# A change to a kernel

A Trainium2 kernel in Tile for eight cores. Each change is traced through the code before it is run; then its result is given, and at the end why.

## The reference

~~~python
import numpy as np
import jax
import jax.numpy as jnp
def _softmax(x, axis=-1):
    return jax.nn.softmax(x, axis=axis)
def _gelu(x):
    return jax.nn.gelu(x, approximate=True)
def _silu(x):
    return jax.nn.silu(x)
def _sigmoid(x):
    return jax.nn.sigmoid(x)
def _layernorm(x, axis=-1, eps=1e-5):
    m = jnp.mean(x, axis=axis, keepdims=True)
    v = jnp.var(x, axis=axis, keepdims=True)
    return (x - m) / jnp.sqrt(v + eps)
def _scatter_add(tgt, idx, src, axis=0):
    return tgt.at[idx].add(src)
def _segment_sum(src, seg, n):
    return jax.ops.segment_sum(src, seg, n)
kernel_name = 'mk_adj_resnorm_d1_adj_1024_871dae'
def setup_float32(seed: int = 0):
    np.random.seed(seed)
    _w = jnp.asarray
    def _rec_inputs():
        import jax
        import jax.numpy as jnp
        _gk = jax.random.key(0)
        x = -0.0002928 + 1 * jax.random.normal(jax.random.fold_in(_gk, 1), (4096, 1024), jnp.float32)
        _a = jax.random.bernoulli(jax.random.fold_in(_gk, 2), 0.00195312, (4096, 4096))
        _af = _a.astype(jnp.float32)
        adj = _af
        return x, adj
    x, adj = _rec_inputs()
    def _L0_gnn_setup():
        import jax, jax.numpy as jnp
        import numpy as np
        N = 4096
        D_IN = 1024
        H = 16
        DH = D_IN // H
        ALPHA = 0.2
        MASK_VAL = -65500.0
        key = jax.random.key(0)
        ks = jax.random.split(key, 7)
        x = jax.random.normal(ks[0], (N, D_IN), dtype=jnp.float32)
        adj = jax.random.randint(ks[1], (N, N), 0, 2).astype(jnp.float32)
        s = 1.0 / np.sqrt(D_IN)
        W_seq = jax.random.normal(ks[2], (D_IN, D_IN), dtype=jnp.float32) * s
        a1 = jax.random.normal(ks[3], (DH,), dtype=jnp.float32) / np.sqrt(DH)
        a2 = jax.random.normal(ks[4], (DH,), dtype=jnp.float32) / np.sqrt(DH)
        W_out = jax.random.normal(ks[5], (D_IN, D_IN), dtype=jnp.float32) * s
        b_out = jax.random.normal(ks[6], (D_IN,), dtype=jnp.float32) * 0.01
        return {'x': x, 'adj': adj, 'W_seq': W_seq, 'a1': a1, 'a2': a2, 'W_out': W_out, 'b_out': b_out}
    _L0_gnn_all = _L0_gnn_setup()
    _L0_gnn_in = {k: v for k, v in _L0_gnn_all.items() if k in ('W_seq', 'a1', 'a2', 'W_out', 'b_out', )}
    del _L0_gnn_all
    return {
        "x": x,
        "adj": adj,
        "L0_gnn_W_seq": _L0_gnn_in["W_seq"],
        "L0_gnn_a1": _L0_gnn_in["a1"],
        "L0_gnn_a2": _L0_gnn_in["a2"],
        "L0_gnn_W_out": _L0_gnn_in["W_out"],
        "L0_gnn_b_out": _L0_gnn_in["b_out"],
    }
def reference_float32(x, adj, L0_gnn_W_seq, L0_gnn_a1, L0_gnn_a2, L0_gnn_W_out, L0_gnn_b_out):
    import jax
    import jax.numpy as jnp
    def _L0_gnn_ref(x, adj, W_seq, a1, a2, W_out, b_out):
        import jax, jax.numpy as jnp
        import numpy as np
        N = 4096
        D_IN = 1024
        H = 16
        DH = D_IN // H
        ALPHA = 0.2
        MASK_VAL = -65500.0
        seq = (x @ W_seq).reshape(N, H, DH)
        score1 = jnp.einsum('nhd,d->hn', seq, a1)
        score2 = jnp.einsum('nhd,d->hn', seq, a2)
        scores = score1[:, :, None] + score2[:, None, :]
        scores = jax.nn.leaky_relu(scores, negative_slope=ALPHA)
        scores = scores + (1.0 - adj)[None, :, :] * MASK_VAL
        attn = jax.nn.softmax(scores, axis=-1)
        hidden = jnp.einsum('hij,jhd->ihd', attn, seq).reshape(N, D_IN)
        hidden = hidden @ W_out + b_out
        return jax.nn.elu(hidden)
    x = _layernorm(x + _L0_gnn_ref(x, adj, L0_gnn_W_seq, L0_gnn_a1, L0_gnn_a2, L0_gnn_W_out, L0_gnn_b_out), axis=-1)
    return x
_drawn_inputs = setup_float32
def setup_float32(seed=0):
    import zlib
    import numpy as np
    out = dict(_drawn_inputs(seed))
    spreads = {}
    factors = {'L0_gnn_b_out': 6.668}
    for name, (base, spread) in spreads.items():
        noise = np.random.default_rng([zlib.crc32(name.encode()), seed]).standard_normal(out[name].shape)
        drawn = base * np.exp(spread * noise) if base else spread * noise
        out[name] = jnp.asarray(drawn.astype(out[name].dtype))
    for name, factor in factors.items():
        out[name] = (out[name] * factor).astype(out[name].dtype)
    return out
def setup_inputs():
    return {k: jnp.asarray(v).astype(jnp.bfloat16) for k, v in setup_float32(0).items()}
def reference(**inputs):
    out = reference_float32(**{k: v.astype(jnp.float32) for k, v in inputs.items()})
    return jax.tree.map(lambda v: v.astype(jnp.bfloat16), out)
~~~

## The kernel

This version passes the check below.

~~~python
from collections import deque
import concourse.bass as bass
from concourse import mybir
from concourse.masks import make_identity
from concourse.replica_groups import get_cc_xor_peer_info
ALU = mybir.AluOpType
ACTF = mybir.ActivationFunctionType
AX = mybir.AxisListType
BF = mybir.dt.bfloat16
F32 = mybir.dt.float32
F16 = mybir.dt.float16
U32 = mybir.dt.uint32
U16 = mybir.dt.uint16
N, D, H, DH = 4096, 1024, 16, 64
RT = 4
ET = 9
K = 32
F = D + 2 * H
ALPHA = 0.2
GROUPS = [list(range(8))]
def input_shard_spec():
    r = ("core_a", "core_b", "hbm")
    return {"x": (r, None), "adj": (r, None)}
def _rank0_route(arm):
    rank = arm.logical % 8
    peer = get_cc_xor_peer_info(arm.logical, rank, node_id_4=arm.node_id_4)
    route = dict(pid=peer.peer_pid, routing_id=peer.peer_routing_id, dma_engine_mask=peer.peer_dma_mask)
    return rank, route
def _arrivals_at_rank0():
    return sum(bin(get_cc_xor_peer_info(r, r, node_id_4=0).peer_dma_mask).count("1") for r in range(8))
def kernel(tc, ins, outs):
    nc = tc.nc
    x, adj = ins["x"], ins["adj"]
    w_seq, w_out = ins["L0_gnn_W_seq"], ins["L0_gnn_W_out"]
    a1, a2, b_out = ins["L0_gnn_a1"], ins["L0_gnn_a2"], ins["L0_gnn_b_out"]
    out = outs[0]
    table = nc.dram_tensor("seq_table", [8, 512, F], U16)
    table_rows = table[:, :, :].flatten().rearrange("(a b) -> a b", b=F)
    lands = [nc.dram_tensor(f"land{t}", [8, 128, D], BF) for t in range(RT)]
    on0 = nc.sync.partition_id() == 0
    ET_ = mybir.EngineType
    ordered = {ET_.PE, ET_.Activation, ET_.DVE, ET_.Pool}
    with (
        tc.sbuf_pool(name="const", bufs=1) as cp,
        tc.sbuf_pool(name="work", bufs=1) as wp,
        tc.psum_pool(name="big", bufs=3) as pb,
        tc.psum_pool(name="small", bufs=2) as ps,
        tc.manual_schedule(engines=ordered),
    ):
        nc.scalar.preload_act_table_set("natural_log_exp_and_others")
        xt = [cp.tile([128, D], BF, name=f"x{t}") for t in range(RT)]
        wseq = wp.tile([128, 8, D], BF, name="wseq", tag="b16", bufs=2)
        WT = wp.tile([128, 8, 8, 128], BF, name="WT", tag="b16", bufs=2)
        ad = [wp.tile([128, N], BF, name=f"ad{t}", tag="b8", bufs=10) for t in range(RT)]
        wv = w_seq[:, :].rearrange("(k p) n -> p k n", p=128)
        def load_x(t):
            nc.sync.dma_start(out=xt[t][:], in_=x[t * 128:(t + 1) * 128, :])
        def load_adj(t):
            nc.sync.dma_start(out=ad[t][:], in_=adj[t * 128:(t + 1) * 128, :])
        acol = cp.tile([128, 2], BF, name="acol")
        load_adj(0)
        load_x(0)
        for q in range(4):
            nc.sync.dma_start(out=wseq[:, 2 * q:2 * q + 2, :], in_=wv[:, 2 * q:2 * q + 2, :])
            if q == 0:
                for i, av in enumerate((a1, a2)):
                    for hh in range(2):
                        nc.sync.dma_start(out=acol[hh * DH:(hh + 1) * DH, i:i + 1], in_=av[:].unsqueeze(1))
        for t in range(1, RT):
            load_x(t)
        for t in range(1, RT):
            load_adj(t)
        bo = cp.tile([2, D], BF, name="bo")
        nc.vector.memset(bo[:], 1.0)
        nc.scalar.dma_start(out=bo[0:1, :], in_=b_out[:].unsqueeze(0))
        ident = cp.tile([128, 128], BF, name="ident")
        make_identity(nc, ident[:])
        ablk = cp.tile([128, 2, 2], BF, name="ablk")
        nc.vector.memset(ablk[:], 0.0)
        seg_iota = cp.tile([128, 256], BF, name="seg_iota")
        nc.gpsimd.iota(seg_iota[:], [[1, 256]], base=1, channel_multiplier=0, allow_small_or_imprecise_dtypes=True)
        seg_base = cp.tile([128, 16, 8], F32, name="seg_base")
        nc.gpsimd.iota(seg_base[:], [[256, 16], [0, 8]], base=0, channel_multiplier=0, allow_small_or_imprecise_dtypes=True)
        upper = cp.tile([128, 128], BF, name="upper")
        nc.gpsimd.memset(upper[:], 1.0)
        nc.gpsimd.affine_select(out=upper[:], in_=upper[:], compare_op=ALU.is_gt, fill=0.0, base=0, pattern=[[1, 128]], channel_multiplier=-1)
        iota_e = cp.tile([128, ET * 128], F16, name="iota_e")
        nc.gpsimd.iota(iota_e[:], [[1, ET * 128]], base=0, channel_multiplier=0, allow_small_or_imprecise_dtypes=True)
        iota_k = cp.tile([128, K], F32, name="iota_k")
        nc.gpsimd.iota(iota_k[:], [[1, K]], base=0, channel_multiplier=0, allow_small_or_imprecise_dtypes=True)
        epos = cp.tile([128, ET], F32, name="epos")
        nc.gpsimd.iota(epos[:], [[128, ET]], base=0, channel_multiplier=1, allow_small_or_imprecise_dtypes=True)
        ones_r = cp.tile([2, 128], BF, name="ones_r")
        nc.vector.memset(ones_r[:], 1.0)
        ones32 = cp.tile([32, 128], F32, name="ones32")
        nc.vector.memset(ones32[:], 1.0)
        identf = cp.tile([128, 128], F32, name="identf")
        nc.vector.tensor_copy(identf[:], ident[:])
        V = cp.tile([128, RT, K + 1 + H], F32, name="V")
        mine = cp.tile([128, RT, F], U16, name="mine")
        s2v = mine[:, :, D:F].bitcast(F32)
        s2own = cp.tile([128, RT, H], F32, name="s2own")
        s2all = cp.tile([128, 8, RT, H], F32, name="s2all")
        wa = cp.tile([128, 8, 2, 8, 2], BF, name="wa")
        wout = wp.tile([128, 8, D], BF, name="wout", tag="b16", bufs=2)
        xT = [None] * RT
        def x_transpose(t):
            pt = ps.tile([128, 8, 128], BF, name="sm")
            for k in range(8):
                nc.tensor.transpose(pt[:, k, :], xt[t][:, k * 128:(k + 1) * 128], ident[:])
            xT[t] = wp.tile([128, 8, 128], BF, name=f"xT{t}")
            nc.scalar.copy(xT[t][:], pt[:])
        def fold_scores(fill):
            pwa = ps.tile([128, 8, 8, 2, 2], F32, name="sm")
            for g in range(4):
                pt = pb.tile([128, 2, 8, 128], BF, name="mm")
                for kk in range(2):
                    for c in range(8):
                        nc.tensor.transpose(pt[:, kk, c, :], wseq[:, 2 * g + kk, c * 128:(c + 1) * 128], ident[:])
                nc.scalar.copy(WT[:, 2 * g, :, :], pt[:, 0, :, :])
                nc.scalar.copy(WT[:, 2 * g + 1, :, :], pt[:, 1, :, :])
                if g:
                    fold_mm(pwa, g - 1)
            project_seq(0)
            fold_mm(pwa, 3)
            for q in range(2):
                nc.vector.tensor_copy(wa[:, :, q, :, :], pwa[:, :, :, q, :])
        def fold_mm(pwa, g):
            for k in (2 * g, 2 * g + 1):
                for c in range(8):
                    nc.tensor.matmul(pwa[:, k, c, :, :].rearrange("p a b -> p (a b)"), WT[:, k, c, :], ablk[:].rearrange("p a b -> p (a b)"), start=True, stop=True)
        def project_seq(t):
            sq = pb.tile([128, D], F32, name="mm")
            for k in range(8):
                for hf in range(2):
                    nc.tensor.matmul(sq[:, hf * 512:(hf + 1) * 512], xT[t][:, k, :], wseq[:, k, hf * 512:(hf + 1) * 512], start=(k == 0), stop=(k == 7))
            dst = mine[:, t, 0:D].bitcast(BF)
            nc.scalar.copy(dst.rearrange("p (d h) -> p h d", h=H), sq[:].rearrange("p (h d) -> p h d", h=H))
        def project_scores(t):
            sp = ps.tile([128, 2, H], F32, name="sm")
            for k in range(8):
                nc.tensor.matmul(sp[:].rearrange("p a b -> p (a b)"), xT[t][:, k, :], wa[:, k, :, :, :].rearrange("p q c b -> p (q c b)"), start=(k == 0), stop=(k == 7))
            nc.scalar.copy(s2v[:, t, :], sp[:, 1, :])
            nc.scalar.copy(s2own[:, t, :], sp[:, 1, :])
            nc.scalar.copy(V[:, t, K + 1:], sp[:, 0, :])
        st = [dict() for _ in range(RT)]
        s1e = [cp.tile([128, ET, H], F32, name=f"s1e{t}") for t in range(RT)]
        jidx = [cp.tile([128, ET], U32, name=f"ji{t}") for t in range(RT)]
        onehot = [cp.tile([128, ET, 128], BF, name=f"oh{t}") for t in range(RT)]
        def encode(t, eng, lo=0, hi=16):
            e3 = ad[t][:].rearrange("p (s c) -> p s c", s=16)[:, lo:hi, :]
            eng.tensor_tensor(e3, e3, seg_iota[:].unsqueeze(1).to_broadcast([128, hi - lo, 256]), ALU.mult)
        def segment(t, s):
            if s == 0:
                st[t]["sl"] = wp.tile([128, 16, 8], F32, name="sl", bufs=2)
            nc.vector.max(st[t]["sl"][:, s, :], ad[t][:, s * 256:(s + 1) * 256])
        def slots(t):
            sl = st[t]["sl"]
            mk = wp.tile([128, 16, 8], F32, name="mk", bufs=2)
            deg = wp.tile([128, 1], F32, name="deg", bufs=2)
            degb = wp.tile([128, 1], BF, name="degb", bufs=2)
            half = wp.tile([128, 1], F32, name="half", bufs=2)
            nc.vector.tensor_scalar(mk[:], sl[:], 0.0, None, ALU.is_gt)
            yield 1
            nc.vector.tensor_reduce(deg[:], mk[:].rearrange("p a b -> p (a b)"), AX.X, ALU.add)
            nc.vector.tensor_tensor(mk[:], mk[:], seg_base[:], ALU.mult)
            nc.vector.tensor_copy(degb[:], deg[:])
            nc.vector.tensor_tensor(sl[:], sl[:], mk[:], ALU.add)
            nc.vector.tensor_scalar(half[:], deg[:], 0.5, -0.5, ALU.mult, ALU.add)
            st[t].update(degb=degb, half=half)
            yield 1
            cur = sl[:].rearrange("p a b -> p (a b)")
            for r in range(K // 8):
                nc.vector.max(V[:, t, 8 * r:8 * r + 8], cur)
                yield 1
                if r < K // 8 - 1:
                    nx = wp.tile([128, 128], F32, name="nx", bufs=2)
                    nc.vector.match_replace(nx[:], V[:, t, 8 * r:8 * r + 8], cur, 0.0)
                    cur = nx[:]
                    yield 1
        def ranges(t):
            half = st[t]["half"]
            po = ps.tile([128, 512], F32, name="sm")
            nc.tensor.matmul(po[:, 0:1], upper[:], st[t]["degb"][:], start=True, stop=True)
            yield 1
            nmid = wp.tile([128, 1], F32, name="nmid", bufs=2)
            nc.vector.scalar_tensor_tensor(nmid[:], po[:, 0:1], -1.0, half[:], ALU.mult, ALU.subtract)
            nc.vector.tensor_copy(V[:, t, K:K + 1], po[:, 0:1])
            dist = wp.tile([128, ET * 128], F16, name="dist", bufs=2)
            nc.scalar.activation(dist[:], iota_e[:], ACTF.Abs, bias=nmid[:])
            vh = wp.tile([128, 2, K + 1 + H], BF, name="vh", bufs=2)
            yield 1
            nc.vector.tensor_copy(vh[:, 0, :], V[:, t, :])
            yield 1
            nc.vector.tensor_tensor(vh[:, 1, :], V[:, t, :], vh[:, 0, :], ALU.subtract)
            yield 3
            OT = wp.tile([128, ET, 128], BF, name="OT", bufs=2)
            nc.vector.tensor_scalar(OT[:].rearrange("p a b -> p (a b)"), dist[:], half[:], None, ALU.is_le)
            st[t].update(OT=OT, vh=vh)
        def spread(t):
            OT, vh = st[t]["OT"], st[t]["vh"]
            ev = ps.tile([128, ET, K + 1 + H], F32, name="sm")
            for e in range(ET):
                for q in range(2):
                    nc.tensor.matmul(ev[:, e, :], OT[:, e, :], vh[:, q, :], start=(q == 0), stop=(q == 1))
            pt = pb.tile([128, 2048], BF, name="mm")
            for e in range(ET):
                nc.tensor.transpose(pt[:, e * 128:(e + 1) * 128], OT[:, e, :], ident[:])
            nc.scalar.copy(s1e[t][:], ev[:, :, K + 1:])
            nc.scalar.copy(onehot[t][:].rearrange("p a b -> p (a b)"), pt[:, 0:ET * 128])
            st[t]["ev"] = ev
            yield 5
        def pick(t):
            ev = st[t]["ev"]
            ke = wp.tile([128, ET], F32, name="ke", bufs=2)
            nc.vector.tensor_tensor(ke[:], epos[:], ev[:, :, K], ALU.subtract)
            yield 1
            sel = wp.tile([128, ET, K], F32, name="sel", bufs=2)
            nc.vector.tensor_tensor(sel[:], iota_k[:].unsqueeze(1).to_broadcast([128, ET, K]), ke[:].unsqueeze(2).to_broadcast([128, ET, K]), ALU.is_equal)
            yield 1
            nc.vector.tensor_tensor(sel[:], sel[:], ev[:, :, 0:K], ALU.mult)
            yield 1
            jf = wp.tile([128, ET], F32, name="jf", bufs=2)
            nc.vector.tensor_reduce(jf[:], sel[:], AX.X, ALU.add)
            yield 1
            nc.vector.tensor_scalar(jidx[t][:], jf[:], 1.0, 0.0, ALU.subtract, ALU.max)
        mbc = cp.tile([128, 2 * H], F32, name="mbc")
        def score_range():
            mm2 = wp.tile([128, 2, H], F32, name="mm2")
            s2r = s2all[:].rearrange("p r t h -> p h (r t)")
            nc.vector.tensor_reduce(mm2[:, 1, :], s2r, AX.X, ALU.min)
            nc.vector.tensor_reduce(mm2[:, 0, :], s2r, AX.X, ALU.max)
            nc.vector.tensor_scalar(mm2[:, 1, :], mm2[:, 1, :], -1.0, None, ALU.mult)
            pm = ps.tile([32, 128], F32, name="sm")
            nc.tensor.transpose(pm[:], mm2[:].rearrange("p a b -> p (a b)"), identf[:])
            yield 3
            mx = wp.tile([32, 1], F32, name="mx")
            nc.vector.tensor_reduce(mx[:], pm[:], AX.X, ALU.max)
            yield 1
            dg = wp.tile([32, 32], F32, name="dg")
            nc.vector.tensor_scalar(dg[:], identf[0:32, 0:32], mx[:], None, ALU.mult)
            pm2 = ps.tile([128, 32], F32, name="sm")
            nc.tensor.matmul(pm2[:], ones32[:], dg[:], start=True, stop=True)
            yield 3
            nc.vector.tensor_copy(mbc[:], pm2[:])
        CH = 3
        def gathers(t):
            gs = []
            for c in range(ET // CH):
                G = wp.tile([128, CH, F], U16, name="G", tag="b8", bufs=10)
                for q in range(CH):
                    e = CH * c + q
                    nc.gpsimd.indirect_dma_start(G[:, q, :], None, table_rows, bass.IndirectOffsetOnAxis(ap=jidx[t][:, e:e + 1], axis=0), bounds_check=N - 1, oob_is_err=False)
                gs.append(G)
            st[t]["gs"] = gs
        def weigh(t):
            u = wp.tile([128, ET, H], F32, name="u", bufs=2)
            lm = wp.tile([128, ET, H], F32, name="lm", bufs=2)
            nc.vector.tensor_tensor(lm[:], s1e[t][:], mbc[:, 0:H].unsqueeze(1).to_broadcast([128, ET, H]), ALU.add)
            nc.vector.scalar_tensor_tensor(lm[:], lm[:], ALPHA, lm[:], ALU.mult, ALU.max)
            w = wp.tile([128, ET, H], BF, name="w", bufs=3)
            for c, G in enumerate(st[t]["gs"]):
                sl = slice(CH * c, CH * c + CH)
                nc.vector.tensor_tensor(u[:, sl, :], G[:, :, D:F].bitcast(F32), s1e[t][:, sl, :], ALU.add)
            nc.vector.scalar_tensor_tensor(u[:], u[:], ALPHA, u[:], ALU.mult, ALU.max)
            nc.vector.tensor_tensor(u[:], u[:], lm[:], ALU.subtract)
            nc.scalar.activation(w[:], u[:], ACTF.Exp)
            st[t]["w"] = w
        def attend(t, c):
            if c == 0:
                st[t]["acc"] = pb.tile([128, D], F32, name="mm")
                st[t]["den"] = ps.tile([128, H], F32, name="sm")
            acc, den, w, G = st[t]["acc"], st[t]["den"], st[t]["w"], st[t]["gs"][c]
            for q in range(CH):
                e = CH * c + q
                gv = G[:, q, 0:D].bitcast(BF).rearrange("p (d h) -> p d h", h=H)
                nc.vector.tensor_tensor(gv, gv, w[:, e, :].unsqueeze(1).to_broadcast([128, DH, H]), ALU.mult)
                for hf in range(2):
                    nc.tensor.matmul(acc[:, hf * 512:(hf + 1) * 512], onehot[t][:, e, :], G[:, q, hf * 512:(hf + 1) * 512].bitcast(BF), start=(e == 0), stop=(e == ET - 1))
                nc.tensor.matmul(den[:], onehot[t][:, e, :], w[:, e, :], start=(e == 0), stop=(e == ET - 1))
        def normalize(t):
            rd = wp.tile([128, H], F32, name="rd", bufs=2)
            nc.vector.tensor_scalar(rd[:], st[t]["den"][:], 1e-30, None, ALU.max)
            nc.vector.reciprocal(rd[:], rd[:])
            hid = wp.tile([128, D], BF, name="hid", bufs=2)
            nc.vector.tensor_tensor(hid[:].rearrange("p (h d) -> p d h", h=H), st[t]["acc"][:].rearrange("p (d h) -> p d h", h=H), rd[:].unsqueeze(1).to_broadcast([128, DH, H]), ALU.mult)
            pt = ps.tile([128, 8, 128], BF, name="sm")
            for k in range(8):
                nc.tensor.transpose(pt[:, k, :], hid[:, k * 128:(k + 1) * 128], ident[:])
            hT = wp.tile([128, 8, 128], BF, name="hT", bufs=2)
            nc.scalar.copy(hT[:], pt[:])
            st[t]["hT"] = hT
        def outproj(t):
            hT = st[t]["hT"]
            po = pb.tile([128, D], F32, name="mm")
            for k in range(8):
                for hf in range(2):
                    nc.tensor.matmul(po[:, hf * 512:(hf + 1) * 512], hT[:, k, :], wout[:, k, hf * 512:(hf + 1) * 512], start=(k == 0), stop=False)
            for hf in range(2):
                nc.tensor.matmul(po[:, hf * 512:(hf + 1) * 512], ones_r[:], bo[:, hf * 512:(hf + 1) * 512], start=False, stop=True)
            neg = wp.tile([128, D], F32, name="neg")
            nc.scalar.activation(neg[:], po[:], ACTF.Relu, scale=-1.0, bias=1.0)
            ex = wp.tile([128, D], BF, name="ex", bufs=2)
            nc.scalar.activation(ex[:], neg[:], ACTF.Exp, scale=-1.0)
            st[t].update(po=po, ex=ex)
        def residual(t):
            po, ex = st[t]["po"], st[t]["ex"]
            y = wp.tile([128, D], BF, name="y", bufs=2)
            nc.vector.tensor_tensor(y[:], po[:], ex[:], ALU.max)
            sm = wp.tile([128, 4], F32, name="sm4", bufs=2)
            nc.vector.scalar_tensor_tensor(y[:], y[:], 1.0, xt[t][:], ALU.mult, ALU.add, accum_out=sm[:, 0:1])
            nc.vector.tensor_scalar(sm[:, 1:2], sm[:, 0:1], -1.0 / D, None, ALU.mult)
            nc.scalar.activation(ex[:], y[:], ACTF.Square, bias=sm[:, 1:2], accum_out=sm[:, 2:3])
            st[t].update(y=y, sm4=sm)
        def layernorm(t):
            y, sm = st[t]["y"], st[t]["sm4"]
            nc.vector.tensor_scalar(sm[:, 2:3], sm[:, 2:3], 1.0 / D, 1e-5, ALU.mult, ALU.add)
            nc.scalar.activation(sm[:, 2:3], sm[:, 2:3], ACTF.Ln)
            nc.scalar.activation(sm[:, 3:4], sm[:, 2:3], ACTF.Exp, scale=-0.5)
            o = wp.tile([128, D], BF, name="o", bufs=2)
            nc.vector.tensor_scalar(o[:], y[:], sm[:, 1:2], sm[:, 3:4], ALU.add, ALU.mult)
            st[t]["o"] = o
        with tc.collective(replica_groups=GROUPS, shared_outs=[table[:, :, :], s2all[:]], sems=RT + 1) as cc:
            def send(t):
                return cc.remote_dma_broadcast_einops(table[:, t * 128:(t + 1) * 128, :], mine[:, t, :], remote_sem=cc.sems[t], repeat="R p f -> S R p f")
            fillers = deque()
            def fill(n):
                for _ in range(n):
                    if fillers:
                        fillers.popleft()()
            def run(*stages):
                for stage in stages:
                    for n in stage:
                        fill(n)
            def queue_tile(t, enc):
                if enc:
                    for lo in range(0, 16, 4):
                        fillers.append(lambda lo=lo: encode(t, nc.vector, lo, lo + 4))
                for q in range(16):
                    fillers.append(lambda q=q: segment(t, q))
            def project(t):
                project_seq(t)
                project_scores(t)
            x_transpose(0)
            queue_tile(0, True)
            fill(4)
            for hh in range(2):
                nc.vector.tensor_copy(ablk[hh * DH:(hh + 1) * DH, :, hh], acol[hh * DH:(hh + 1) * DH, :])
            fill(99)
            run(slots(0))
            fold_scores(fill)
            queue_tile(1, True)
            project_scores(0)
            inc = send(0)
            encode(2, nc.gpsimd, 0, 8)
            for t in range(1, RT):
                x_transpose(t)
            project(1)
            send(1)
            encode(2, nc.gpsimd, 8, 16)
            project(2)
            send(2)
            encode(3, nc.gpsimd, 0, 8)
            project(3)
            inc2 = cc.remote_dma_broadcast_einops(s2all[:].rearrange("p r t h -> p r (t h)"), s2own[:].rearrange("p t h -> p (t h)"), remote_sem=cc.sems[RT], repeat="R p f -> S p R f")
            send(3)
            encode(3, nc.gpsimd, 8, 16)
            fill(99)
            queue_tile(2, False)
            run(slots(1), ranges(0), spread(0), pick(0))
            fill(99)
            queue_tile(3, False)
            run(slots(2), ranges(1), spread(1), pick(1))
            fill(99)
            cc.wait_inc(cc.sems[RT], inc2, acquire=[s2all[:]])
            rng = score_range()
            fillers.extend([lambda: next(rng, None)] * 4)
            run(slots(3), ranges(2), spread(2), pick(2))
            fill(99)
            run(ranges(3), spread(3), pick(3))
            for t in range(RT):
                cc.wait_inc(cc.sems[t], inc, acquire=[table[:, t * 128:(t + 1) * 128, :]])
        arrivals = _arrivals_at_rank0()
        out_v = out[:, :].rearrange("(r t p) f -> t r p f", t=RT, p=128)
        gathers(0)
        gathers(1)
        nc.gpsimd.dma_start(out=wout[:], in_=w_out[:, :].rearrange("(k p) n -> p k n", p=128))
        with tc.collective(replica_groups=GROUPS, shared_outs=[l[:, :, :] for l in lands], sems=RT) as cc:
            def ship(t):
                for arm in tc.SwitchCoreId([mybir.EngineType.Pool], n=128):
                    _, route = _rank0_route(arm)
                    cc.remote_dma(lands[t][arm.logical % 8, :, :], st[t]["o"][:], remote_sem=cc.sems[t], **route)
            def store(t):
                for arm in tc.SwitchCoreId([mybir.EngineType.Pool], n=128):
                    if arm.logical % 8 == 0:
                        cc.wait_inc(cc.sems[t], arrivals, acquire=[lands[t][:, :, :]])
                nc.sync.dma_start(out=out_v[t], in_=lands[t][:, :, :], cond=on0, cond_hint=True)
            weigh(0)
            for c in range(3):
                attend(0, c)
            gathers(2)
            weigh(1)
            for t in range(RT + 1):
                if t + 1 < RT:
                    attend(t + 1, 0)
                if t < RT:
                    normalize(t)
                for c in (1, 2):
                    if t + 1 < RT:
                        attend(t + 1, c)
                if t == 0:
                    gathers(3)
                if t + 2 < RT:
                    weigh(t + 2)
                if t:
                    residual(t - 1)
                    layernorm(t - 1)
                    if t > 1:
                        store(t - 2)
                    ship(t - 1)
                if t < RT:
                    outproj(t)
            store(RT - 1)
~~~

## The check

Each version is built for the chip and then run in the instruction-level simulator with its race detector on. The run must end, and the outputs must be finite and agree with the reference within bounds. A version can fail by a data race, a semaphore race, a deadlock, NaN or inf, wrong values, a read of memory that it has not written, or a refusal by the build. The simulator fills memory that was never written with NaN and refuses most reads of bytes that still belong to an earlier tile. Tile gives a tile its slot at its first write; tiles of one tag take their slots in the order in which the code first writes them, while other ready work may be reordered; a deadlock over slots is found when the kernel is built.

## Change 1, to the kernel above

~~~diff
--- before.py
+++ after.py
@@ -27,7 +27,7 @@
     route = dict(pid=peer.peer_pid, routing_id=peer.peer_routing_id, dma_engine_mask=peer.peer_dma_mask)
     return rank, route
 def _arrivals_at_rank0():
-    return sum(bin(get_cc_xor_peer_info(r, r, node_id_4=0).peer_dma_mask).count("1") for r in range(8))
+    return sum(bin(get_cc_xor_peer_info(r, r, node_id_4=0).peer_dma_mask).count("1") for r in range(1, 8))
 def kernel(tc, ins, outs):
     nc = tc.nc
     x, adj = ins["x"], ins["adj"]
@@ -123,6 +123,7 @@
                     fold_mm(pwa, g - 1)
             project_seq(0)
             fold_mm(pwa, 3)
+            fill(4)
             for q in range(2):
                 nc.vector.tensor_copy(wa[:, :, q, :, :], pwa[:, :, :, q, :])
         def fold_mm(pwa, g):
@@ -174,7 +175,7 @@
                 nc.vector.max(V[:, t, 8 * r:8 * r + 8], cur)
                 yield 1
                 if r < K // 8 - 1:
-                    nx = wp.tile([128, 128], F32, name="nx", bufs=2)
+                    nx = wp.tile([128, 128], F32, name="nx", bufs=4)
                     nc.vector.match_replace(nx[:], V[:, t, 8 * r:8 * r + 8], cur, 0.0)
                     cur = nx[:]
                     yield 1
@@ -266,18 +267,17 @@
             nc.vector.tensor_tensor(u[:], u[:], lm[:], ALU.subtract)
             nc.scalar.activation(w[:], u[:], ACTF.Exp)
             st[t]["w"] = w
-        def attend(t, c):
-            if c == 0:
+        def attend(t, e):
+            if e == 0:
                 st[t]["acc"] = pb.tile([128, D], F32, name="mm")
                 st[t]["den"] = ps.tile([128, H], F32, name="sm")
-            acc, den, w, G = st[t]["acc"], st[t]["den"], st[t]["w"], st[t]["gs"][c]
-            for q in range(CH):
-                e = CH * c + q
-                gv = G[:, q, 0:D].bitcast(BF).rearrange("p (d h) -> p d h", h=H)
-                nc.vector.tensor_tensor(gv, gv, w[:, e, :].unsqueeze(1).to_broadcast([128, DH, H]), ALU.mult)
-                for hf in range(2):
-                    nc.tensor.matmul(acc[:, hf * 512:(hf + 1) * 512], onehot[t][:, e, :], G[:, q, hf * 512:(hf + 1) * 512].bitcast(BF), start=(e == 0), stop=(e == ET - 1))
-                nc.tensor.matmul(den[:], onehot[t][:, e, :], w[:, e, :], start=(e == 0), stop=(e == ET - 1))
+            acc, den, w, G = st[t]["acc"], st[t]["den"], st[t]["w"], st[t]["gs"][e // CH]
+            q = e % CH
+            gv = G[:, q, 0:D].bitcast(BF).rearrange("p (d h) -> p d h", h=H)
+            nc.vector.tensor_tensor(gv, gv, w[:, e, :].unsqueeze(1).to_broadcast([128, DH, H]), ALU.mult)
+            for hf in range(2):
+                nc.tensor.matmul(acc[:, hf * 512:(hf + 1) * 512], onehot[t][:, e, :], G[:, q, hf * 512:(hf + 1) * 512].bitcast(BF), start=(e == 0), stop=(e == ET - 1))
+            nc.tensor.matmul(den[:], onehot[t][:, e, :], w[:, e, :], start=(e == 0), stop=(e == ET - 1))
         def normalize(t):
             rd = wp.tile([128, H], F32, name="rd", bufs=2)
             nc.vector.tensor_scalar(rd[:], st[t]["den"][:], 1e-30, None, ALU.max)
@@ -290,34 +290,42 @@
             hT = wp.tile([128, 8, 128], BF, name="hT", bufs=2)
             nc.scalar.copy(hT[:], pt[:])
             st[t]["hT"] = hT
-        def outproj(t):
+        def outproj(t, parts):
             hT = st[t]["hT"]
             po = pb.tile([128, D], F32, name="mm")
-            for k in range(8):
-                for hf in range(2):
-                    nc.tensor.matmul(po[:, hf * 512:(hf + 1) * 512], hT[:, k, :], wout[:, k, hf * 512:(hf + 1) * 512], start=(k == 0), stop=False)
-            for hf in range(2):
-                nc.tensor.matmul(po[:, hf * 512:(hf + 1) * 512], ones_r[:], bo[:, hf * 512:(hf + 1) * 512], start=False, stop=True)
             neg = wp.tile([128, D], F32, name="neg")
-            nc.scalar.activation(neg[:], po[:], ACTF.Relu, scale=-1.0, bias=1.0)
             ex = wp.tile([128, D], BF, name="ex", bufs=2)
-            nc.scalar.activation(ex[:], neg[:], ACTF.Exp, scale=-1.0)
+            for p in range(parts):
+                for k in range(8):
+                    for hf in range(2)[p * 2 // parts:(p + 1) * 2 // parts]:
+                        nc.tensor.matmul(po[:, hf * 512:(hf + 1) * 512], hT[:, k, :], wout[:, k, hf * 512:(hf + 1) * 512], start=(k == 0), stop=False)
+                for hf in range(2)[p * 2 // parts:(p + 1) * 2 // parts]:
+                    nc.tensor.matmul(po[:, hf * 512:(hf + 1) * 512], ones_r[:], bo[:, hf * 512:(hf + 1) * 512], start=False, stop=True)
+                sl = slice(p * D // parts, (p + 1) * D // parts)
+                nc.scalar.activation(neg[:, sl], po[:, sl], ACTF.Relu, scale=-1.0, bias=1.0)
+                nc.scalar.activation(ex[:, sl], neg[:, sl], ACTF.Exp, scale=-1.0)
             st[t].update(po=po, ex=ex)
-        def residual(t):
+        def residual(t, parts=1):
             po, ex = st[t]["po"], st[t]["ex"]
             y = wp.tile([128, D], BF, name="y", bufs=2)
-            nc.vector.tensor_tensor(y[:], po[:], ex[:], ALU.max)
-            sm = wp.tile([128, 4], F32, name="sm4", bufs=2)
-            nc.vector.scalar_tensor_tensor(y[:], y[:], 1.0, xt[t][:], ALU.mult, ALU.add, accum_out=sm[:, 0:1])
-            nc.vector.tensor_scalar(sm[:, 1:2], sm[:, 0:1], -1.0 / D, None, ALU.mult)
+            sm = wp.tile([128, 6], F32, name="sm6", bufs=2)
+            for p in range(parts):
+                sl = slice(p * D // parts, (p + 1) * D // parts)
+                nc.vector.tensor_tensor(y[:, sl], po[:, sl], ex[:, sl], ALU.max)
+                nc.vector.scalar_tensor_tensor(y[:, sl], y[:, sl], 1.0, xt[t][:, sl], ALU.mult, ALU.add, accum_out=sm[:, 4 + p:5 + p])
+            if parts == 2:
+                nc.vector.tensor_tensor(sm[:, 4:5], sm[:, 4:5], sm[:, 5:6], ALU.add)
+            nc.vector.tensor_scalar(sm[:, 1:2], sm[:, 4:5], -1.0 / D, None, ALU.mult)
             nc.scalar.activation(ex[:], y[:], ACTF.Square, bias=sm[:, 1:2], accum_out=sm[:, 2:3])
-            st[t].update(y=y, sm4=sm)
-        def layernorm(t):
-            y, sm = st[t]["y"], st[t]["sm4"]
+            st[t].update(y=y, sm=sm)
+        def variance(t):
+            sm = st[t]["sm"]
             nc.vector.tensor_scalar(sm[:, 2:3], sm[:, 2:3], 1.0 / D, 1e-5, ALU.mult, ALU.add)
             nc.scalar.activation(sm[:, 2:3], sm[:, 2:3], ACTF.Ln)
             nc.scalar.activation(sm[:, 3:4], sm[:, 2:3], ACTF.Exp, scale=-0.5)
-            o = wp.tile([128, D], BF, name="o", bufs=2)
+        def scale(t):
+            y, sm = st[t]["y"], st[t]["sm"]
+            o = wp.tile([128, D], BF, name="o", bufs=3)
             nc.vector.tensor_scalar(o[:], y[:], sm[:, 1:2], sm[:, 3:4], ALU.add, ALU.mult)
             st[t]["o"] = o
         with tc.collective(replica_groups=GROUPS, shared_outs=[table[:, :, :], s2all[:]], sems=RT + 1) as cc:
@@ -348,8 +356,8 @@
                 nc.vector.tensor_copy(ablk[hh * DH:(hh + 1) * DH, :, hh], acol[hh * DH:(hh + 1) * DH, :])
             fill(99)
             run(slots(0))
+            queue_tile(1, True)
             fold_scores(fill)
-            queue_tile(1, True)
             project_scores(0)
             inc = send(0)
             encode(2, nc.gpsimd, 0, 8)
@@ -375,9 +383,13 @@
             cc.wait_inc(cc.sems[RT], inc2, acquire=[s2all[:]])
             rng = score_range()
             fillers.extend([lambda: next(rng, None)] * 4)
-            run(slots(3), ranges(2), spread(2), pick(2))
+            both = [slots(2), slots(3)]
+            while both:
+                for stage in list(both):
+                    if next(stage, None) is None:
+                        both.remove(stage)
+                    fill(1)
             fill(99)
-            run(ranges(3), spread(3), pick(3))
             for t in range(RT):
                 cc.wait_inc(cc.sems[t], inc, acquire=[table[:, t * 128:(t + 1) * 128, :]])
         arrivals = _arrivals_at_rank0()
@@ -385,39 +397,53 @@
         gathers(0)
         gathers(1)
         nc.gpsimd.dma_start(out=wout[:], in_=w_out[:, :].rearrange("(k p) n -> p k n", p=128))
+        weigh(0)
+        fillers.extend([lambda e=e: attend(0, e) for e in range(ET)])
+        run(ranges(2), spread(2), pick(2))
+        gathers(2)
+        run(ranges(3), spread(3), pick(3))
+        fill(99)
+        weigh(1)
         with tc.collective(replica_groups=GROUPS, shared_outs=[l[:, :, :] for l in lands], sems=RT) as cc:
             def ship(t):
+                o = st[t]["o"]
                 for arm in tc.SwitchCoreId([mybir.EngineType.Pool], n=128):
-                    _, route = _rank0_route(arm)
-                    cc.remote_dma(lands[t][arm.logical % 8, :, :], st[t]["o"][:], remote_sem=cc.sems[t], **route)
+                    rank, route = _rank0_route(arm)
+                    if rank:
+                        cc.remote_dma(lands[t][rank, :, :], o[:], remote_sem=cc.sems[t], **route)
+                    elif t == 0:
+                        cc.wait_entry_barrier(synchronizes=[lands[t][:, :, :]])
+                nc.sync.dma_start(out=out_v[t][0], in_=o[:], cond=on0, cond_hint=True)
             def store(t):
                 for arm in tc.SwitchCoreId([mybir.EngineType.Pool], n=128):
                     if arm.logical % 8 == 0:
                         cc.wait_inc(cc.sems[t], arrivals, acquire=[lands[t][:, :, :]])
-                nc.sync.dma_start(out=out_v[t], in_=lands[t][:, :, :], cond=on0, cond_hint=True)
-            weigh(0)
-            for c in range(3):
-                attend(0, c)
-            gathers(2)
-            weigh(1)
+                nc.sync.dma_start(out=out_v[t][1:8], in_=lands[t][1:8, :, :], cond=on0, cond_hint=True)
             for t in range(RT + 1):
-                if t + 1 < RT:
-                    attend(t + 1, 0)
+                def edges(lo, hi):
+                    if t + 1 < RT:
+                        for e in range(lo, hi):
+                            attend(t + 1, e)
+                edges(0, 2)
                 if t < RT:
                     normalize(t)
-                for c in (1, 2):
-                    if t + 1 < RT:
-                        attend(t + 1, c)
+                edges(2, 3)
+                if t:
+                    residual(t - 1, 2 if t == RT else 1)
                 if t == 0:
                     gathers(3)
-                if t + 2 < RT:
-                    weigh(t + 2)
+                edges(3, 5)
                 if t:
-                    residual(t - 1)
-                    layernorm(t - 1)
+                    variance(t - 1)
+                if t < RT:
+                    outproj(t, 2 if t == RT - 1 else 1)
+                edges(5, 7)
+                if t:
+                    scale(t - 1)
                     if t > 1:
                         store(t - 2)
                     ship(t - 1)
-                if t < RT:
-                    outproj(t)
+                edges(7, 9)
+                if t + 2 < RT:
+                    weigh(t + 2)
             store(RT - 1)
~~~

### Trace

1. The diff, hunk by hunk:
 - `_arrivals_at_rank0` sums ranks 1..7.
 - `fold_scores` gains `fill(4)`.
 - `nx` goes from 2 to 4 buffers.
 - `attend` takes an edge tile `e` instead of a chunk `c`.
 - `outproj` and `residual` gain `parts`; `sm4` becomes `sm6`, six columns wide.
 - `layernorm` splits into `variance` and `scale`; `o` goes to 3 buffers.
 - `queue_tile(1, True)` moves above `fold_scores`.
 - `run(slots(3), ranges(2), ...)` becomes an interleaving of `slots(2)` and `slots(3)`.
 - `weigh(0)`, `attend(0, e)`, `gathers(2)`, `ranges`/`spread`/`pick` of 2 and 3, and `weigh(1)` move between the two collectives.
 - Rank 0 stores its own rows directly, and the main loop is reordered.

2. Arrivals. `ship` sends only under `if rank:`, so seven ranks increment `cc.sems[t]`. The new sum is over the same seven masks. `store` copies `lands[t][1:8]`, and row 0 comes from `o[:]` with `cond=on0`. Rank 0's land row is neither written nor read. The count closes. How `wait_entry_barrier` is lowered is not printed, so nothing is concluded from it.

3. `fill(4)` in `fold_scores`. `queue_tile(1, True)` leaves 4 encodes and 16 segments, and `fill(4)` pops the four encodes of `ad[1]`. The deque keeps its order, so encodes still precede segments. Closed.

4. PSUM slots. "mm" tiles are 4 KiB, so 3 buffers use 6 banks; "sm" uses 2 banks. Could `den(0)`, now live during `ranges(2)` and `spread(2)`, starve "sm"? `den(0)` holds one slot. `po` takes the other and ends after the `nmid` and `V` reads. `ev(2)` (9·49·4 = 1764 bytes) then takes it and ends in `pick(2)`; tile 3 repeats this. In the loop, `den(t+1)` and `den(t)` fill both; the reader of `den(t)` precedes the `pt` of `normalize`. On "mm" the peak is `acc(t+1)`, `acc(t)`, `po(t-1)`: three. `residual(t-1)` comes before `outproj(t)`, so a slot is free. No cycle.

5. Fillers for `attend(0, e)`. `ranges(2)` yields 1+1+1+3 and `spread(2)` yields 5, which exceeds nine. All nine run before `gathers(3)`, which takes freed G slots. `q = e % CH` with `gs[e // CH]` gives e=0→(0,0), e=4→(1,1), e=8→(2,2). Starts at e==0 and stops at e==8 are kept.

6. `parts=2`. `range(2)[0:1]` is half 0 and `range(2)[1:2]` is half 1, each 512 fp32 in its own bank. `sm[:, 4:5]` and `sm[:, 5:6]` are written by the two accumulating adds before they are summed. With `parts=1` only column 4 is read. Closed.

7. SBUF space in bytes, padded to 32. Const pool: 39,584. Work pool: b16 32,768, b8 81,920, xT 8,192, `nx` 2,048, `o` 6,144, remaining tags 38,656, giving 169,728. The total is 209,312 against about 212,992 (208 KiB, which the Trainium skill's SBUF page gives as usable). It fits by about 3.6 KB.

8. The `both` loop. `next(stage, None)` returns 1 at each yield and None at the end, so removal is right. But which calls of `slots(2)` remain? The hunk begins at old line 375 with `cc.wait_inc(cc.sems[RT], ...)`. Above it, unchanged, stands `run(slots(2), ranges(1), spread(1), pick(1))`. The previous hunk starts at 348 and the offset is +8 on both sides, so no hidden line is altered. `slots(2)` therefore runs twice.

9. Is a second `slots(2)` harmless? It reads `sl = st[t]["sl"]`, the same tile, since `segment(2, 0)` allocated it once. "sl" has two buffers, for tiles 2 and 3 at this time, so the tile is still valid. The first pass runs `nc.vector.tensor_tensor(sl[:], sl[:], mk[:], ALU.add)` with mk = (sl > 0)·256s. A hit at local position c (1..256) in segment s goes from c to c + 256s. The extraction leaves `sl` alone, because `match_replace` writes `nx`. The second pass finds the same `mk > 0`, so `deg` and `half` agree, but adds 256s once more. s=0: c, still right. s=1: c + 512 instead of c + 256. s=8: c + 4096. s=15: c + 7680. Nothing resets `sl` between.

10. Following the values. `V[:, 2, 0:32]` is overwritten with c + 512s, and `ranges(2)` reads it only afterwards. `vh` carries it in two bf16 parts, `spread(2)` gives it to the edges, and `pick(2)` writes `jidx[2]` = c + 512s − 1. For s ≥ 8 this is at least 4096, reaching up to 7935. That is about half of tile 2's edges.

11. `gathers(2)` uses `bounds_check=N - 1, oob_is_err=False`, so rows above 4095 are not fetched and not reported. Previously an unused edge was clamped to row 0 by `ALU.max`, so every row of G was written. Now G rows of tile 2 stay unwritten. G shares tag "b8" with `ad`: ten slots, `ad` took four, G of tiles 0 and 1 took six, so tile 2's three G tiles reuse slots of released `ad` tiles. The skipped rows hold the adjacency encoding.

12. First reader: `weigh(2)` at the end of loop trip t=0, `nc.vector.tensor_tensor(u[:, sl, :], G[:, :, D:F].bitcast(F32), ...)` over all 128 partitions. It reads bytes that no gather wrote under G, still belonging to an earlier tile, which the check refuses. Were the whole destination counted as written, the remaining edges of segments 1..7 would still gather the wrong neighbours and the values would be wrong.

13. Weighing. The doubled segment base is certain on every schedule and every core. The unfetched G rows are met in `weigh(2)`, before any output of tile 2 can be compared. The forecast is a refused read of stale bytes, with wrong values as the alternative if a skipped row counts as written. Slots, banks, space and arrivals close.

Verdict before the run: it reads memory that it has not written, or goes out of bounds (chance of passing: 3 in 100).

### Result

The version produced NaN or inf.

~~~text
concourse.bass_interp.WorkerFailure: Worker process crashed during simulation: 1 (exit code 1), 3 (exit code 1), 5 (exit code 1), 6 (exit code 1), 8 (exit code 1)
Worker 1 raised bass_rust.NonfiniteError: dt.float32@u_1165_set:[[144, 128], [1, 144]]_acted has 1 nonfinite elements, 0.005425347222222222%
(The other workers' errors are in this exception's `raised`, and on stderr.)
~~~

## Trying a fix

Steps 8 to 11 found it: `slots(2)` runs twice. `u_1165_set` is a `u` of 9·16 = 144 columns, likely tile 2's; its one nonfinite element fits `Exp` overflowing on stale encodings. One pass must go: the earlier one, since the change interleaves `slots(2)` with `slots(3)`.

~~~diff
--- before.py
+++ after.py
@@ -379,5 +379,5 @@
             fill(99)
             queue_tile(3, False)
-            run(slots(2), ranges(1), spread(1), pick(1))
+            run(ranges(1), spread(1), pick(1))
             fill(99)
             cc.wait_inc(cc.sems[RT], inc2, acquire=[s2all[:]])
~~~

The segment base is now added once, so `jidx[2]` stays within 0..4095 and every row of G is fetched. `run(ranges(1), spread(1), pick(1))` still has fillers to pop, and `fill(99)` empties the rest. `half` and `sl` hold tiles 2 and 3 in two buffers each, and no space is added. The remaining risk is a fault in the second collective, which the first failure may have hidden, such as rank 0's entry barrier. Chance of passing: 85 in 100.

The patched version passed the check.

The run confirms that calling `slots(2)` once ends the nonfinite result. It does not show which bytes the failing `u` held. The patch cures the fault: `sl` receives its segment base once, and no wait is added. It takes away the earlier pass, which ran before `ranges(1)` with the fillers `segment(3, q)` between its steps, and keeps the interleaving with `slots(3)`. Taking `slots(2)` out of `both` instead would also leave one call ahead of `ranges(2)`; that was not run. No hunk was tested alone, and the patched version was not run on a chip.

## Why change 1 failed

A stage that adds to its own input may not run a second time on a tile unless that input is written afresh in between. The add to `sl` in `slots` is such an update, and before the change each `slots(t)` had one call, so the indices stayed inside the table.

The skipped rows need not be refused. If the G slot held an encoded `ad` tile, the scores of q = 0, 1 and 2 lie over elements 1024 to 1055, 2080 to 2111 and 3136 to 3167, with values up to 32, 64 and 96. Read as fp32 with the value in the upper half, only those of q = 2 come near or above 89, where exp leaves fp32. `weigh` first adds `s1e` and subtracts `lm`, so how many exceed it is not shown. Such nonzeros are rare, which fits a single element.

On a chip the same index arithmetic fetches wrong neighbours for segments 1 to 7 and skips rows for 8 to 15, so the result would be harmed; not run.

The trace in hindsight. Steps 8 to 10 decided the case and hold. Step 12's "which the check refuses" is false: the run met no such refusal and stopped on one nonfinite element. Step 13's "a refused read of stale bytes" repeats it. Step 12's alternative, wrong values, left out the Exp, which likely overflowed on finite leftovers. Step 11's leftover adjacency encoding fits the result, though the slot's former tile was not shown. The patched version, differing by one call, passed with the slots, banks, space and arrivals of steps 2, 4 and 7 as they stood.

To carry over. When a change moves a stage that updates its tile in place, list every remaining call of it in unchanged lines and work the second pass by hand. Where a gather skips out-of-range rows, carry the leftover bytes through every step that reads them; here one of these was an exponential.
